# A change to a kernel

A Trainium2 kernel in raw Bass. Each change is traced through the code before it is run; then its result is given, and at the end why.

## The inputs

From the reference program:

~~~python
kernel_name = 'mk_rec_standalone_d1_rec_r8_165e10'
~~~

The reference program's inputs, by name, type and shape:

~~~text
r_dense_x: float32 [2048, 13]
r_sparse_off: int32 [26, 2048]
L0_rec_sparse_idx: int32 [26, 2048]
L0_rec_emb_tables: float32 [26, 12500, 64]
L0_rec_W_bot0: float32 [13, 512]
L0_rec_b_bot0: float32 [512]
L0_rec_W_bot1: float32 [512, 256]
L0_rec_b_bot1: float32 [256]
L0_rec_W_bot2: float32 [256, 64]
L0_rec_b_bot2: float32 [64]
L0_rec_W_top0: float32 [415, 512]
L0_rec_b_top0: float32 [512]
L0_rec_W_top1: float32 [512, 256]
L0_rec_b_top1: float32 [256]
L0_rec_W_top2: float32 [256, 1]
L0_rec_b_top2: float32 [1]
~~~

## The kernel

This version passes the check below.

~~~python
from contextlib import ExitStack
import concourse.bass as bass
from concourse import mybir
F32 = mybir.dt.float32
BF16 = mybir.dt.bfloat16
F16 = mybir.dt.float16
I32 = mybir.dt.int32
ALU = mybir.AluOpType
ACT = mybir.ActivationFunctionType
AX = mybir.AxisListType
P = 128
T = 26
FEA = T + 1
ROWS = 12500
D = 64
B = 2048
NB = B // P
HALF = B // 2
STEPS = 2 * NB - 1
DENSE, H0, H1 = 13, 512, 256
Y0, Y1 = 512, 256
CH = 256
NCH = B // CH
HCH = CH // 2
QUAD = 4
FPAD = 32
PAD = FPAD - FEA
NJ = (T - PAD + QUAD - 1) // QUAD
SUB = 4
UNITS = HCH // (SUB * QUAD)
GB = 2 * SUB * QUAD
BANK = 512
BEATS = 8
ROWS_LEFT = NB + NB // 2 - 1
LAG = NB - 2
def build(nc, off, idx, tables, xT, Wb0, bb0, Wb1, bb1, Wb2, bb2, Wt0, bt0, Wt1, bt1, Wt2, bt2, out):
    with ExitStack() as ctx:
        def sb(name, shape, dt=F32):
            return ctx.enter_context(nc.sbuf_tensor(name, shape, dt))
        def sem(name):
            return ctx.enter_context(nc.semaphore(name))
        featT = sb("featT", [P, FEA * HALF])
        wt0 = sb("wt0", [P, NJ, Y0])
        z = sb("z", [P, 2, NJ, 2, HCH])
        x_sb = sb("x_sb", [DENSE, B])
        still = sb("still", [P, 2, GB, FPAD])
        moving = sb("moving", [P, 2, GB // QUAD, 2, QUAD, T])
        NR = NB * D
        loop = sb("loop", [P, 2 * NR + 16 * P + NR])
        ge_lo = sb("ge_lo", [P, NB, P], BF16)
        eq_hi = sb("eq_hi", [P, NB, NB], BF16)
        lt_hi = sb("lt_hi", [P, NB, NB], BF16)
        lo_all = sb("lo_all", [P, (T + 1) * NB], F16)
        hi_all = sb("hi_all", [P, (T + 1) * NB], F16)
        lo_slot = sb("lo_slot", [P, NB])
        idx_all = sb("idx_all", [P, (T + 2) * NB], I32)
        idx_slot = sb("idx_slot", [P, 2, NB], I32)
        seg = sb("seg", [P, 2, NB])
        k_row = sb("k_row", [1, T * 32], I32)
        ident = sb("ident", [P, P])
        iota_l = sb("iota_l", [P, P], BF16)
        ones = sb("ones", [P, P], BF16)
        zeros = sb("zeros", [P, P], BF16)
        iota_h = sb("iota_h", [P, NB])
        bag_base = sb("bag_base", [P, NB])
        wt2 = sb("wt2", [P, Y1 // P])
        bias = sb("bias", [P, 16])
        cb0, cb1, cb2, ct0, ct1, ct2 = 0, 4, 6, 7, 11, 13
        def parts(tile, *widths):
            at, found = 0, []
            for w in widths:
                found.append(tile[:, at:at + w])
                at += w
            return found
        rows, member, pooled = parts(loop, 2 * NR, 16 * P, NR)
        rows = rows.rearrange("p (a r) -> p a r", a=2)
        member = member.rearrange("p (s b) -> p s b", b=P)
        top0, top1, wt1, y_out = parts(loop, Y0 // P * CH, Y1 // P * CH, Y0 // P * Y1, 2 * CH)
        top0 = top0.rearrange("p (m c) -> p m c", c=CH)
        top1 = top1.rearrange("p (m c) -> p m c", c=CH)
        wt1 = wt1.rearrange("p (k n) -> p k n", n=Y1)
        early = z[:, :, :, :, :].rearrange("p s n h b -> p (s n h b)")
        wb0, wb1, wb2, hid0 = parts(early, H0, H0 // P * H1, H1 // P * D, H0 // P * CH)
        hid1 = still[:, :, :, :].rearrange("p s b f -> p (s b f)")[:, 0:H1 // P * CH]
        wb1 = wb1.rearrange("p (k n) -> p k n", n=H1)
        wb2 = wb2.rearrange("p (k n) -> p k n", n=D)
        hid0 = hid0.rearrange("p (m c) -> p m c", c=CH)
        hid1 = hid1.rearrange("p (m c) -> p m c", c=CH)
        wb0 = wb0[0:DENSE, :]
        late = featT[:, (FEA - 8) * HALF:]
        TN = T * NB
        PW = STEPS + LAG
        (thr_raw, thr_i, lo_i, hi_i, idx_raw, idx_base, passed, block_end, k_of_step, k_int, off0, thr) = parts(
            late, B, TN, TN, TN, TN, TN, (NB - 1) * PW, NB, 32, 32, 1, B + 1)
        thr_raw, thr_i, lo_i, hi_i, idx_raw, idx_base, k_int = (
            x.bitcast(I32) for x in (thr_raw, thr_i, lo_i, hi_i, idx_raw, idx_base, k_int))
        thr_raw, passed, k_of_step, k_int, off0, thr = (x[0:T, :] for x in (thr_raw, passed, k_of_step, k_int, off0, thr))
        ps = ctx.enter_context(nc.psum_tensor("ps", [P, 8 * BANK], F32))
        def bank(n, k=1):
            return ps[:, n * BANK:(n + k) * BANK]
        COUNTS = bank(3)[:, 0:NB]
        ACC = (0, 4)
        off_in, idx_in, w_in, x_in = sem("off_in"), sem("idx_in"), sem("w_in"), sem("x_in")
        top_in = sem("top_in")
        consts_ready = sem("consts_ready")
        pool_step = sem("pool_step")
        dve_step = sem("dve_step")
        idx_ready = sem("idx_ready")
        thr_ready = sem("thr_ready")
        thr_turned = sem("thr_turned")
        digit_ready = sem("digit_ready")
        hot_ready = sem("hot_ready")
        counts_ready = sem("counts_ready")
        seg_ready = sem("seg_ready")
        kint_ready = sem("kint_ready")
        krow_in = sem("krow_in")
        slot_ready = sem("slot_ready")
        rows_in = [[sem(f"rows_in_{par}{h}") for h in "ab"] for par in ("even_", "odd_")]
        member_ready = sem("member_ready")
        member_used = sem("member_used")
        acc_read = sem("acc_read")
        turned = sem("turned")
        turned_read = sem("turned_read")
        mlp_made = sem("mlp_made")
        mlp_read = sem("mlp_read")
        zeros_ready = sem("zeros_ready")
        staged = sem("staged")
        gram_made = sem("gram_made")
        gram_act = sem("gram_act")
        gram_dve = sem("gram_dve")
        spare_act = sem("spare_act")
        spare_dve = sem("spare_dve")
        x_placed = sem("x_placed")
        top_made = sem("top_made")
        top_read = sem("top_read")
        out_done = [sem("out_done_a"), sem("out_done_b")]
        pool_held, dve_held, pe_held = sem("pool_held"), sem("dve_held"), sem("pe_held")
        block = ctx.enter_context(nc.Block())
        def stair_registers(engine_type, t):
            _, ks = nc.values_load_multi_w_load_instructions(
                k_row[0:1, bass.ds(t * 32, STEPS)], engines=(engine_type,), min_val=0, max_val=NB - 1,
                skip_runtime_bounds_check_because="k is a count of at most 15 blocks")
            return [nc.s_assert_within(k, max(0, s - NB + 1), min(NB - 1, s),
                                       skip_runtime_bounds_check_because="the staircase stays within the blocks")
                    for s, k in enumerate(ks)]
        def beat_steps(u):
            return range(4 * u, min(4 * u + 4, STEPS))
        def each_chunk(engine, do):
            do(0, 0, True, False)
            with engine.Fori(0, NCH // 2 - 1) as i:
                do(2 * i + 1, 1, False, False)
                do(2 * i + 2, 0, False, False)
            do(NCH - 1, 1, False, True)
        def copy_unit(eng, copy, cs, spare, done, c, slot, u):
            unit, par, col = UNITS * c + u, u % 2, u * SUB * QUAD
            eng.wait_ge(gram_made, unit + 5)
            banks = ps[:, (4 + 2 * par) * BANK:(6 + 2 * par) * BANK].rearrange("p (g h j) -> p h g j", h=2, g=SUB)
            def z_of(bag):
                return z[:, slot, :, :, col + bag:col + SUB * QUAD:QUAD].rearrange("p n h g -> p h g n")
            for bag in cs:
                last = copy(z_of(bag)[0:FPAD], banks[32 * bag:32 * bag + 32, :, :, bag * T:bag * T + NJ])
            last.then_inc(spare, 1)
            for m in (1, 2, 3, 0):
                if m == 0:
                    eng.wait_ge(spare, unit + 1)
                r = FPAD if m else FEA
                n = len(range(1 + PAD + m, FEA, QUAD))
                for bag in cs:
                    first = bag * T + PAD + m
                    last = copy(z_of(bag)[32 * m:32 * m + r, :, :, 0:n],
                                banks[32 * bag:32 * bag + r, :, :, first:first + (n - 1) * QUAD + 1:QUAD])
            last.then_inc(done, 1)
        def bags_of(at, rows_of, first, end):
            return featT[rows_of, first * HALF:end * HALF].rearrange("p (f b) -> p b f", b=HALF)[
                :, bass.ds(at, GB)]
        def stage_still(copy, at, slot, first, end):
            copy(still[:, slot, :, first:end], bags_of(at, slice(0, P), first, end))
            if first == 0:
                copy(still[:, slot, :, FEA:], bags_of(at, slice(0, P), 0, PAD))
        def stage_moving(copy, at, slot, half, first, end):
            first = max(first, 1)
            rows_of = slice(D * half, D * half + D)
            return copy(moving[rows_of, slot, :, half, :, first - 1:end - 1],
                        bags_of(at, rows_of, first, end).rearrange("p (g b) f -> p g b f", b=QUAD))
        def gram_unit(c, u):
            pe, unit = nc.tensor, UNITS * c + u
            if u % 2 == 0:
                pe.wait_ge(staged, UNITS // 2 * c + (u // 2 + 1))
            pe.wait_ge(gram_act, unit + 1)
            pe.wait_ge(gram_dve, unit + 1)
            slot = u // 2 % 2
            for g in range(SUB):
                group = SUB * (u % 2) + g
                at = (4 + 2 * (u % 2)) * BANK + 2 * P * g
                last = pe.matmul(ps[:, at:at + 2 * P].rearrange("p (h j) -> p h j", h=2)[:, :, 0:QUAD * T],
                                 still[:, slot, QUAD * group:QUAD * (group + 1)].rearrange("p b f -> p (b f)"),
                                 moving[:, slot, group].rearrange("p h b f -> p h (b f)"), start=True, stop=True)
            last.then_inc(gram_made, 1)
        MLP_FROM = T // 2 - NCH
        MLP_TILES = (0, 1, 2, 3), (4, 5, 6)
        @block.sync
        def _(sp):
            sp.dma_start(idx_raw, idx).then_inc(idx_in, 16)
            sp.dma_start(thr_raw, off).then_inc(off_in, 16)
            sp.dma_start(x_sb[:, :], xT).then_inc(x_in, 16)
            sp.dma_start(wb0, Wb0).then_inc(x_in, 16)
            sp.dma_start(wb1, Wb1.rearrange("(k p) n -> p k n", p=P)).then_inc(x_in, 16)
            sp.dma_start(wb2, Wb2.rearrange("(k p) n -> p k n", p=P)).then_inc(x_in, 16)
            for col, vec, n, w in ((cb0, bb0, H0, P), (cb1, bb1, H1, P), (cb2, bb2, D, D),
                                   (ct0, bt0, Y0, P), (ct1, bt1, Y1, P), (ct2, bt2, 1, 1)):
                sp.dma_start(bias[0:w, col:col + n // w], vec).then_inc(w_in, 16)
            sp.dma_start(wt2[:, :], Wt2).then_inc(w_in, 16)
            sp.dma_start(wt0[:, :, :], Wt0).then_inc(w_in, 16)
            sp.wait_ge(kint_ready, 1)
            sp.dma_start(k_row[0:1, :].rearrange("a (t s) -> a t s", t=T), k_int).then_inc(krow_in, 16)
            sp.wait_ge(turned_read, T + 2)
            sp.dma_start(wt1, Wt1.rearrange("(k p) n -> p k n", p=P)).then_inc(top_in, 16)
            answer = out.rearrange("a (h c b) -> a c h b", h=2, c=NCH)
            for c in range(NCH):
                sp.wait_ge(top_read, 7 * (c + 2))
                sp.dma_start(answer[:, c], y_out[0:1, (c % 2) * CH:(c % 2 + 1) * CH].rearrange(
                    "a (h b) -> a h b", h=2)).then_inc(out_done[c % 2], 16)
            for done in out_done:
                sp.wait_ge(done, 16 + 16 * NCH // 2)
        W_IN = 8 * 16
        @block.gpsimd
        def _(pool):
            g = nc.gpsimd
            small = dict(channel_multiplier=0, allow_small_or_imprecise_dtypes=True)
            g.iota(idx_base, [[ROWS, T], [0, NB]], base=0, channel_multiplier=0).then_inc(consts_ready, 1)
            g.memset(ident[:, :], 0.0).then_inc(pool_step, 1)
            pool.wait_ge(pool_step, 1)
            g.affine_select(out=ident[:, :], in_=ident[:, :], compare_op=ALU.not_equal, fill=1.0, base=0,
                            pattern=[[-1, P]], channel_multiplier=1).then_inc(consts_ready, 1)
            g.iota(block_end, [[P, NB]], base=P, **small).then_inc(consts_ready, 1)
            g.iota(iota_l[:, :], [[1, P]], base=0, **small).then_inc(consts_ready, 1)
            g.iota(iota_h[:, :], [[1, NB]], base=0, **small).then_inc(consts_ready, 1)
            g.iota(bag_base[:, :], [[P, NB]], base=0, **small).then_inc(consts_ready, 1)
            g.memset(ones[:, :], 1.0).then_inc(consts_ready, 1)
            g.memset(zeros[:, :], 0.0).then_inc(consts_ready, 1)
            table_rows = tables.rearrange("t r d -> (t r) d")
            with pool.Fori(0, T // 2) as it:
                for par in range(2):
                    for h in range(2):
                        pool.wait_ge(slot_ready, 4 * it + 2 * par + h + 1)
                        pool.sem_inc(pool_held, 1)
                        for k in range(h * NB // 2, (h + 1) * NB // 2):
                            g.indirect_dma_start(
                                rows[:, par, k * D:(k + 1) * D], None, table_rows,
                                bass.IndirectOffsetOnAxis(ap=idx_slot[:, par, k:k + 1], axis=0),
                            ).then_inc(rows_in[par][h], 16)
            g.memset(moving[0:D, :, :, 1], 0.0).then_inc(pool_step, 1)
            g.memset(moving[D:P, :, :, 0], 0.0).then_inc(pool_step, 1)
            pool.wait_ge(pool_step, 3)
            pool.wait_ge(mlp_read, 7 * NCH + 1)
            g.memset(z[32:D, :, NJ - 1], 0.0).then_inc(zeros_ready, 1)
        CONSTS = 8
        @block.vector
        def _(dve):
            v = nc.vector
            chain = [0]
            def link(ins):
                chain[0] += 1
                ins.then_inc(dve_step, 1)
                dve.wait_ge(dve_step, chain[0])
            dve.wait_ge(idx_in, 16)
            dve.wait_ge(consts_ready, 1)
            v.memset(idx_all[:, TN:], 0)
            v.tensor_tensor(idx_all[:, 0:TN], idx_raw, idx_base, ALU.add).then_inc(idx_ready, 1)
            v.memset(pooled, 0.0).then_inc(acc_read, 1)
            dve.wait_ge(off_in, 16)
            v.memset(lo_all[:, TN:], 0.0)
            v.memset(hi_all[:, TN:], 0.0)
            v.memset(thr[:, 0:1], 0.0)
            v.memset(thr[:, B:B + 1], float(B))
            v.tensor_copy(off0, thr_raw[:, 0:1])
            link(v.tensor_copy(thr[:, 1:B], thr_raw[:, 1:B]))
            s = B // 2
            while s:
                n = B // (2 * s)
                mid = thr[:, s:s + (n - 1) * 2 * s + 1:2 * s]
                left = thr[:, 0:(n - 1) * 2 * s + 1:2 * s]
                right = thr[:, 2 * s:2 * s + (n - 1) * 2 * s + 1:2 * s]
                link(v.tensor_tensor(mid, mid, left, ALU.max))
                link(v.tensor_tensor(mid, mid, right, ALU.min))
                s //= 2
            link(v.tensor_scalar(off0, off0, 0.0, None, ALU.max))
            v.tensor_tensor(thr[:, 0:1], off0, thr[:, 1:2], ALU.min).then_inc(thr_ready, 1)
            dve.wait_ge(consts_ready, CONSTS)
            table = passed.rearrange("p (k j) -> p k j", k=NB - 1)
            v.memset(table[:, :, 0:LAG + 1], 0.0)
            v.memset(table[:, :, LAG + NB:], 1.0)
            starts = thr[:, P:B:P].rearrange("p (k j) -> p k j", k=1).broadcast_to([T, NB - 1, NB - 1])
            ends = block_end[0:T, 0:NB - 1].rearrange("p (k j) -> p k j", j=1).broadcast_to([T, NB - 1, NB - 1])
            link(v.tensor_tensor(table[:, :, LAG + 1:LAG + NB], starts, ends, ALU.is_ge))
            diagonal = passed[:, LAG:LAG + (NB - 1) * (PW - 1)].rearrange("p (k s) -> p s k", k=NB - 1)
            v.memset(k_int, 0)
            link(v.tensor_reduce(k_of_step[:, 0:STEPS], diagonal[:, 0:STEPS, :], AX.X, ALU.add))
            v.tensor_copy(k_int[:, 0:STEPS], k_of_step[:, 0:STEPS]).then_inc(kint_ready, 1)
            dve.wait_ge(thr_turned, 1)
            link(v.tensor_copy(thr_i.rearrange("p (t c) -> p c t", t=T),
                               bank(0)[:, 0:TN].rearrange("p (c t) -> p c t", t=T)))
            link(v.tensor_scalar(lo_i, thr_i, P - 1, None, ALU.bitwise_and))
            link(v.tensor_scalar(hi_i, thr_i, 7, None, ALU.arith_shift_right))
            link(v.tensor_copy(lo_all[:, 0:TN], lo_i))
            link(v.tensor_copy(hi_all[:, 0:TN], hi_i))
            def digits(t):
                hi = hi_all[:, bass.ds(t * NB, NB)].rearrange("p (c h) -> p c h", h=1).broadcast_to([P, NB, NB])
                io = iota_h[:, :].rearrange("p (c h) -> p c h", c=1).broadcast_to([P, NB, NB])
                v.tensor_tensor(eq_hi[:, :, :], hi, io, ALU.is_equal)
                v.tensor_tensor(lt_hi[:, :, :], hi, io, ALU.is_lt)
                v.tensor_copy(lo_slot[:, :], lo_all[:, bass.ds(t * NB, NB)]).then_inc(digit_ready, 1)
                dve.wait_ge(digit_ready, t + 1)
                dve.sem_inc(dve_held, 1)
            def low_digit(c):
                return v.tensor_scalar(ge_lo[:, c, :], iota_l[:, :], lo_slot[:, c:c + 1], None, ALU.is_ge)
            def find_seg(par, t):
                dve.wait_ge(counts_ready, t + 1)
                v.tensor_scalar(seg[:, par, :], COUNTS, -1.0, None, ALU.add).then_inc(seg_ready, 1)
            digits(0)
            for c in range(NB):
                last = low_digit(c)
            last.then_inc(hot_ready, 1)
            find_seg(0, 0)
            def table_sums(par, t):
                ks = stair_registers(mybir.EngineType.DVE, t)
                dve.wait_ge(seg_ready, t + 1)
                dve.sem_inc(dve_held, 1)
                for u in range(BEATS):
                    s1 = beat_steps(u)[-1]
                    seen = STEPS * t + STEPS + (s1 - 16) + 1 if s1 >= 16 else STEPS * t + min(s1 + 16, STEPS - 1) + 1
                    dve.wait_ge(member_used, seen)
                    dve.sem_inc(dve_held, 1)
                    for s in beat_steps(u):
                        last = v.tensor_scalar(member[:, s % 16, :], iota_l[:, :], bag_base[:, bass.ds(ks[s] * -1 + s, 1)],
                                               seg[:, par, bass.ds(ks[s], 1)], ALU.add, ALU.is_equal)
                    last.then_inc(member_ready, 1)
                    if u == 0:
                        digits(t + 1)
                    for c in range(4 * u, min(4 * u + 4, NB)):
                        last = low_digit(c)
                    if u == 3:
                        last.then_inc(hot_ready, 1)
                find_seg(1 - par, t + 1)
            dve.wait_ge(krow_in, 16)
            with dve.Fori(0, T // 2) as it:
                for par in range(2):
                    table_sums(par, 2 * it + par)
            def stage(at, slot, first=0, end=FEA):
                stage_still(v.tensor_copy, at, slot, first, end)
                for half in range(2):
                    last = stage_moving(v.tensor_copy, at, slot, half, first, end)
                if end == FEA:
                    last.then_inc(staged, 1)
            dve.wait_ge(mlp_read, 7 * NCH + 1)
            dve.wait_ge(turned_read, T + 1)
            for batch in range(2):
                stage(GB * batch, batch, 0, T)
            dve.wait_ge(turned_read, T + 2)
            for batch in range(2):
                stage(GB * batch, batch, T)
            def chunk(c, slot, first, last):
                if not first:
                    dve.wait_ge(top_made, 7 * c - 3)
                for u in range(UNITS):
                    if u % 2 == 0 and not (first and u == 0) and not (last and u == UNITS - 2):
                        dve.wait_ge(gram_made, UNITS * c + u + 4)
                        stage(HCH * c + GB * (u // 2 + 1), (u // 2 + 1) % 2)
                    copy_unit(dve, v.tensor_copy, (3,), spare_dve, gram_dve, c, slot, u)
            each_chunk(dve, chunk)
        @block.scalar
        def _(act):
            a = nc.scalar
            def hand_indices(par, t, h):
                w = NB // 2
                a.copy(idx_slot[:, par, h * w:(h + 1) * w],
                       idx_all[:, bass.ds(t * NB + h * w, w)]).then_inc(slot_ready, 1)
            def mlp_tile(c, half, i):
                act.wait_ge(mlp_made, 7 * c + 7 * NCH // 2 * half + i + 1)
                src = bank(6 + i % 2)[:, 0:CH]
                if i < 4:
                    a.activation(hid0[:, i, :], src, ACT.Relu, bias=bias[:, cb0 + i:cb0 + i + 1]).then_inc(mlp_read, 1)
                elif i < 6:
                    a.activation(hid1[:, i - 4, :], src, ACT.Relu,
                                 bias=bias[:, cb1 + i - 4:cb1 + i - 3]).then_inc(mlp_read, 1)
                else:
                    a.activation(featT[D * half:D * half + D, bass.ds(c * CH, CH)], src[0:D, :],
                                 ACT.Relu, bias=bias[0:D, cb2:cb2 + 1]).then_inc(mlp_read, 1)
            def copy_turned(par, t):
                act.wait_ge(turned, t + 1)
                a.copy(featT[:, bass.ds(t * HALF, HALF)], bank(ACC[par], 2)).then_inc(turned_read, 1)
            def table(par, t, tile=None):
                tiles = MLP_TILES[par] if tile else ()
                for i in tiles[:1]:
                    tile(i)
                copy_turned(1 - par, t)
                for i in tiles[1:3]:
                    tile(i)
                act.wait_ge(member_used, t * STEPS + STEPS + ROWS_LEFT)
                hand_indices(par, t + 2, 0)
                for i in tiles[3:]:
                    tile(i)
                act.wait_ge(member_used, t * STEPS + 2 * STEPS)
                hand_indices(par, t + 2, 1)
                a.copy(pooled.rearrange("p (j h d) -> p h j d", h=2, d=D),
                       bank(ACC[par], 2).rearrange("p (h j d) -> p h j d", h=2, d=D)).then_inc(acc_read, 1)
            act.wait_ge(idx_ready, 1)
            for par in range(2):
                for h in range(2):
                    hand_indices(par, par, h)
            act.wait_ge(w_in, W_IN)
            act.wait_ge(thr_turned, 1)
            with act.Fori(0, MLP_FROM) as it:
                for par in range(2):
                    table(par, 2 * it + par)
            for half in range(2):
                with act.Fori(0, NCH // 2) as c:
                    for par in range(2):
                        table(par, 2 * c + (2 * MLP_FROM + NCH * half + par), lambda i: mlp_tile(c, half, i))
            copy_turned(1, T)
            def top_tile(c, slot, i):
                act.wait_ge(top_made, 7 * c + i + 8)
                if i < 4:
                    a.activation(top0[:, i, :], bank(i)[:, 0:CH], ACT.Relu,
                                 bias=bias[:, ct0 + i:ct0 + i + 1]).then_inc(top_read, 1)
                elif i < 6:
                    a.activation(top1[:, i - 4, :], bank(i - 4)[:, 0:CH], ACT.Relu,
                                 bias=bias[:, ct1 + i - 4:ct1 + i - 3]).then_inc(top_read, 1)
                else:
                    act.wait_ge(out_done[slot], 8 * c + (16 - 8 * slot))
                    a.activation(y_out[0:1, slot * CH:(slot + 1) * CH], bank(2)[0:1, 0:CH], ACT.Sigmoid,
                                 bias=bias[0:1, ct2:ct2 + 1]).then_inc(top_read, 1)
            def chunk(c, slot, first, last):
                if not first:
                    act.wait_ge(top_made, 7 * c - 3)
                for u in range(UNITS):
                    copy_unit(act, a.copy, (0, 1, 2), spare_act, gram_act, c, slot, u)
                    if u == UNITS - 2:
                        for half in range(2):
                            x = a.copy(z[D:P, slot, NJ - 1, half, :],
                                       featT[D * half:D * half + D, bass.ds(c * HCH, HCH)])
                        x.then_inc(x_placed, 1)
                    if u and not first:
                        top_tile(c - 1, 1 - slot, u - 1)
            each_chunk(act, chunk)
            for i in range(7):
                top_tile(NCH - 1, 1, i)
        @block.tensor
        def _(pe):
            mm = nc.tensor.matmul
            pe.sem_inc(member_used, STEPS)
            pe.sem_inc(turned_read, 1)
            pe.sem_inc(mlp_read, 1)
            pe.sem_inc(gram_made, 4)
            pe.sem_inc(gram_act, 2)
            pe.sem_inc(gram_dve, 2)
            pe.sem_inc(top_made, 7)
            pe.sem_inc(top_read, 7)
            pe.sem_inc(out_done[0], 16)
            pe.sem_inc(out_done[1], 16)
            pe.wait_ge(consts_ready, CONSTS)
            pe.wait_ge(thr_ready, 1)
            for c in range(NB):
                last = nc.tensor.transpose(bank(0)[:, c * T:(c + 1) * T], thr[:, c * P:(c + 1) * P], ident[0:T, 0:T])
            last.then_inc(thr_turned, 1)
            def count(t):
                pe.wait_ge(hot_ready, t + 1)
                for c in range(NB):
                    mm(COUNTS, ones[:, :], lt_hi[:, c, :], start=(c == 0), stop=False)
                for c in range(NB):
                    last = mm(COUNTS, ge_lo[:, c, :], eq_hi[:, c, :], start=False, stop=(c == NB - 1))
                last.then_inc(counts_ready, 1)
            count(0)
            def top_tile(c, slot, i):
                zc = z[:, slot].rearrange("p n h b -> p n (h b)")
                if i == 0:
                    pe.wait_ge(x_placed, c + 1)
                    pe.wait_ge(gram_act, UNITS * c + (UNITS + 2))
                    pe.wait_ge(gram_dve, UNITS * c + (UNITS + 2))
                if i < 4:
                    pe.wait_ge(top_read, 7 * c + (5, 6, 7, 4)[i])
                    dst = bank(i)[:, 0:CH]
                    pairs = [(wt0[:, n, i * P:(i + 1) * P], zc[:, n]) for n in range(NJ)]
                else:
                    pe.wait_ge(top_read, 7 * c + (11, 11, 13)[i - 4])
                    if i < 6:
                        dst = bank(i - 4)[:, 0:CH]
                        pairs = [(wt1[:, k, (i - 4) * P:(i - 3) * P], top0[:, k, :]) for k in range(Y0 // P)]
                    else:
                        dst = bank(2)[0:1, 0:CH]
                        pairs = [(wt2[:, k:k + 1], top1[:, k, :]) for k in range(Y1 // P)]
                for k, (weights, columns) in enumerate(pairs):
                    last = mm(dst, weights, columns, start=(k == 0), stop=(k == len(pairs) - 1))
                last.then_inc(top_made, 1)
            def mlp_tile(c, half, i):
                n7 = 7 * c + 7 * NCH // 2 * half
                pe.wait_ge(mlp_read, n7 + (1, 1, 2, 3, 5, 5, 7)[i])
                if i < 4:
                    pe.sem_inc(pe_held, 1)
                dst = bank(6 + i % 2)[:, 0:CH]
                if i < 4:
                    mm(dst, wb0[:, i * P:(i + 1) * P], x_sb[:, bass.ds(half * HALF + c * CH, CH)],
                       start=True, stop=True).then_inc(mlp_made, 1)
                elif i < 6:
                    for k in range(H0 // P):
                        last = mm(dst, wb1[:, k, (i - 4) * P:(i - 3) * P], hid0[:, k, :],
                                  start=(k == 0), stop=(k == H0 // P - 1))
                    last.then_inc(mlp_made, 1)
                else:
                    for k in range(H1 // P):
                        last = mm(dst[0:D, :], wb2[:, k, :], hid1[:, k, :], start=(k == 0), stop=(k == H1 // P - 1))
                    last.then_inc(mlp_made, 1)
            def turn(par, t):
                pe.wait_ge(acc_read, t + 1)
                for j in range(NB // 2):
                    last = nc.tensor.transpose(bank(ACC[par], 2)[:, j * P:(j + 1) * P],
                                               pooled[:, j * P:(j + 1) * P], ident[:, :])
                last.then_inc(turned, 1)
            def table(par, it, t, tile=None):
                ks = stair_registers(mybir.EngineType.PE, t)
                acc = ACC[par]
                pe.wait_ge(turned_read, t + 1)
                for h in range(2):
                    mm(bank(acc + h)[:, 0:D], zeros[:, :], zeros[:, 0:D], start=True, stop=False, skip_group_check=True)
                pe.wait_ge(rows_in[par][0], 128 * it + 128)
                for u in range(BEATS):
                    if u == 2:
                        turn(1 - par, t)
                        pe.wait_ge(rows_in[par][1], 128 * it + 128)
                    pe.wait_ge(member_ready, t * BEATS + u + 1)
                    for s in beat_steps(u):
                        mm(ps[:, bass.ds(ks[s] * -D + (s * D + acc * BANK), D)], member[:, s % 16, :],
                           rows[:, par, bass.ds(ks[s] * D, D)], start=False, stop=(s == STEPS - 1),
                           skip_group_check=True).then_inc(member_used, 1)
                    if u == 5:
                        count(t + 1)
                    if tile and u % 2 == 0 and u // 2 < len(MLP_TILES[par]):
                        tile(MLP_TILES[par][u // 2])
            pe.wait_ge(krow_in, 16)
            pe.wait_ge(x_in, 64)
            pe.wait_ge(w_in, W_IN)
            with pe.Fori(0, MLP_FROM) as it:
                for par in range(2):
                    table(par, it, 2 * it + par)
            for half in range(2):
                it0 = MLP_FROM + NCH // 2 * half
                with pe.Fori(0, NCH // 2) as c:
                    for par in range(2):
                        table(par, c + it0, 2 * c + (2 * it0 + par), lambda i: mlp_tile(c, half, i))
            turn(1, T)
            pe.wait_ge(zeros_ready, 1)
            def chunk(c, slot, first, last):
                for u in range(UNITS):
                    gram_unit(c, u)
                    if u and not first:
                        top_tile(c - 1, 1 - slot, u - 1)
                if first:
                    pe.wait_ge(top_in, 16)
            each_chunk(pe, chunk)
            for i in range(7):
                top_tile(NCH - 1, 1, i)
_INS = ["off", "idx", "tables", "xT", "Wb0", "bb0", "Wb1", "bb1", "Wb2", "bb2", "Wt0", "bt0", "Wt1", "bt1", "Wt2", "bt2"]
def kernel(r_dense_x, r_sparse_off, L0_rec_sparse_idx, L0_rec_emb_tables, L0_rec_W_bot0, L0_rec_b_bot0,
           L0_rec_W_bot1, L0_rec_b_bot1, L0_rec_W_bot2, L0_rec_b_bot2, L0_rec_W_top0, L0_rec_b_top0,
           L0_rec_W_top1, L0_rec_b_top1, L0_rec_W_top2, L0_rec_b_top2):
    import numpy as np
    import concourse.bacc as bacc
    from concourse.bass_utils import run_bass_kernel_spmd as run
    def column(vec, w):
        return np.ascontiguousarray(np.asarray(vec).reshape(-1, w).T)
    w0 = np.asarray(L0_rec_W_top0)
    wt0 = np.zeros((P, NJ, Y0), w0.dtype)
    row = D
    for i in range(FEA):
        for j in range(i + 1, FEA):
            n, m = divmod(j - 1 - PAD, QUAD)
            at = (32 * m + i, n) if j > PAD else (FEA + i, j - 1)
            wt0[at] = w0[row]
            row += 1
    wt0[D:P, NJ - 1] = w0[0:D]
    data = {
        "off": np.asarray(r_sparse_off),
        "idx": np.ascontiguousarray(np.asarray(L0_rec_sparse_idx).reshape(T, NB, P).transpose(2, 0, 1).reshape(P, T * NB)),
        "tables": np.asarray(L0_rec_emb_tables),
        "xT": np.ascontiguousarray(np.asarray(r_dense_x).T),
        "Wb0": np.asarray(L0_rec_W_bot0), "bb0": column(L0_rec_b_bot0, P),
        "Wb1": np.asarray(L0_rec_W_bot1), "bb1": column(L0_rec_b_bot1, P),
        "Wb2": np.asarray(L0_rec_W_bot2), "bb2": column(L0_rec_b_bot2, D),
        "Wt0": wt0, "bt0": column(L0_rec_b_top0, P),
        "Wt1": np.asarray(L0_rec_W_top1), "bt1": column(L0_rec_b_top1, P),
        "Wt2": column(L0_rec_W_top2, P), "bt2": column(L0_rec_b_top2, 1),
    }
    nc = bacc.Bacc("TRN2", target_bir_lowering=False, num_devices=1)
    args = [nc.dram_tensor(n, data[n].shape, mybir.dt.from_np(data[n].dtype), kind="ExternalInput").ap() for n in _INS]
    out = nc.dram_tensor("out", (1, B), F32, kind="ExternalOutput").ap()
    build(nc, *args, out)
    result = run(nc, [data], core_ids=[0])
    return result.results[0]["out"].reshape(B)
~~~

## The check

Each version is built for the chip and then run in the instruction-level simulator with its race detector on. The run must end, and the outputs must be finite and agree with the reference within bounds. A version can fail by a data race, a semaphore race, a deadlock, NaN or inf, wrong values, a read of memory that it has not written, or a refusal by the build. The simulator fills memory that was never written with NaN and refuses most reads of bytes that still belong to an earlier tile.

## Change 1, to the kernel above

~~~diff
--- before.py
+++ after.py
@@ -43,6 +43,7 @@
         wt0 = sb("wt0", [P, NJ, Y0])
         z = sb("z", [P, 2, NJ, 2, HCH])
         x_sb = sb("x_sb", [DENSE, B])
+        hid1 = sb("hid1", [P, H1 // P, CH])
         still = sb("still", [P, 2, GB, FPAD])
         moving = sb("moving", [P, 2, GB // QUAD, 2, QUAD, T])
         NR = NB * D
@@ -81,11 +82,9 @@
         wt1 = wt1.rearrange("p (k n) -> p k n", n=Y1)
         early = z[:, :, :, :, :].rearrange("p s n h b -> p (s n h b)")
         wb0, wb1, wb2, hid0 = parts(early, H0, H0 // P * H1, H1 // P * D, H0 // P * CH)
-        hid1 = still[:, :, :, :].rearrange("p s b f -> p (s b f)")[:, 0:H1 // P * CH]
         wb1 = wb1.rearrange("p (k n) -> p k n", n=H1)
         wb2 = wb2.rearrange("p (k n) -> p k n", n=D)
         hid0 = hid0.rearrange("p (m c) -> p m c", c=CH)
-        hid1 = hid1.rearrange("p (m c) -> p m c", c=CH)
         wb0 = wb0[0:DENSE, :]
         late = featT[:, (FEA - 8) * HALF:]
         TN = T * NB
@@ -198,6 +197,7 @@
             last.then_inc(gram_made, 1)
         MLP_FROM = T // 2 - NCH
         MLP_TILES = (0, 1, 2, 3), (4, 5, 6)
+        LAST_TILES = (0, 1, 2, 3), (4,)
         @block.sync
         def _(sp):
             sp.dma_start(idx_raw, idx).then_inc(idx_in, 16)
@@ -252,6 +252,7 @@
             g.memset(moving[0:D, :, :, 1], 0.0).then_inc(pool_step, 1)
             g.memset(moving[D:P, :, :, 0], 0.0).then_inc(pool_step, 1)
             pool.wait_ge(pool_step, 3)
+            pool.sem_inc(zeros_ready, 1)
             pool.wait_ge(mlp_read, 7 * NCH + 1)
             g.memset(z[32:D, :, NJ - 1], 0.0).then_inc(zeros_ready, 1)
         CONSTS = 8
@@ -352,7 +353,6 @@
                     last = stage_moving(v.tensor_copy, at, slot, half, first, end)
                 if end == FEA:
                     last.then_inc(staged, 1)
-            dve.wait_ge(mlp_read, 7 * NCH + 1)
             dve.wait_ge(turned_read, T + 1)
             for batch in range(2):
                 stage(GB * batch, batch, 0, T)
@@ -389,8 +389,7 @@
             def copy_turned(par, t):
                 act.wait_ge(turned, t + 1)
                 a.copy(featT[:, bass.ds(t * HALF, HALF)], bank(ACC[par], 2)).then_inc(turned_read, 1)
-            def table(par, t, tile=None):
-                tiles = MLP_TILES[par] if tile else ()
+            def table(par, t, tiles=(), tile=None):
                 for i in tiles[:1]:
                     tile(i)
                 copy_turned(1 - par, t)
@@ -414,10 +413,15 @@
                 for par in range(2):
                     table(par, 2 * it + par)
             for half in range(2):
-                with act.Fori(0, NCH // 2) as c:
+                with act.Fori(0, NCH // 2 - half) as c:
                     for par in range(2):
-                        table(par, 2 * c + (2 * MLP_FROM + NCH * half + par), lambda i: mlp_tile(c, half, i))
+                        table(par, 2 * c + (2 * MLP_FROM + NCH * half + par), MLP_TILES[par],
+                              lambda i: mlp_tile(c, half, i))
+            for par in range(2):
+                table(par, T - 2 + par, LAST_TILES[par], lambda i: mlp_tile(NCH // 2 - 1, 1, i))
+            mlp_tile(NCH // 2 - 1, 1, 5)
             copy_turned(1, T)
+            mlp_tile(NCH // 2 - 1, 1, 6)
             def top_tile(c, slot, i):
                 act.wait_ge(top_made, 7 * c + i + 8)
                 if i < 4:
@@ -516,7 +520,7 @@
                     last = nc.tensor.transpose(bank(ACC[par], 2)[:, j * P:(j + 1) * P],
                                                pooled[:, j * P:(j + 1) * P], ident[:, :])
                 last.then_inc(turned, 1)
-            def table(par, it, t, tile=None):
+            def table(par, it, t, tiles=(), tile=None):
                 ks = stair_registers(mybir.EngineType.PE, t)
                 acc = ACC[par]
                 pe.wait_ge(turned_read, t + 1)
@@ -534,8 +538,8 @@
                            skip_group_check=True).then_inc(member_used, 1)
                     if u == 5:
                         count(t + 1)
-                    if tile and u % 2 == 0 and u // 2 < len(MLP_TILES[par]):
-                        tile(MLP_TILES[par][u // 2])
+                    if u % 2 == 0 and u // 2 < len(tiles):
+                        tile(tiles[u // 2])
             pe.wait_ge(krow_in, 16)
             pe.wait_ge(x_in, 64)
             pe.wait_ge(w_in, W_IN)
@@ -544,11 +548,16 @@
                     table(par, it, 2 * it + par)
             for half in range(2):
                 it0 = MLP_FROM + NCH // 2 * half
-                with pe.Fori(0, NCH // 2) as c:
+                with pe.Fori(0, NCH // 2 - half) as c:
                     for par in range(2):
-                        table(par, c + it0, 2 * c + (2 * it0 + par), lambda i: mlp_tile(c, half, i))
+                        table(par, c + it0, 2 * c + (2 * it0 + par), MLP_TILES[par], lambda i: mlp_tile(c, half, i))
+            for par in range(2):
+                table(par, T // 2 - 1, T - 2 + par, LAST_TILES[par], lambda i: mlp_tile(NCH // 2 - 1, 1, i))
+            mlp_tile(NCH // 2 - 1, 1, 5)
             turn(1, T)
+            mlp_tile(NCH // 2 - 1, 1, 6)
             pe.wait_ge(zeros_ready, 1)
+            pe.wait_ge(mlp_read, 7 * NCH + 1)
             def chunk(c, slot, first, last):
                 for u in range(UNITS):
                     gram_unit(c, u)
@@ -556,6 +565,7 @@
                         top_tile(c - 1, 1 - slot, u - 1)
                 if first:
                     pe.wait_ge(top_in, 16)
+                    pe.wait_ge(zeros_ready, 2)
             each_chunk(pe, chunk)
             for i in range(7):
                 top_tile(NCH - 1, 1, i)
~~~

### Trace

1. The hunks, in order.
 - `hid1 = sb("hid1", [P, H1 // P, CH])`: a new SBUF tensor. The alias of `hid1` onto `still` goes, with its rearrange.
 - `LAST_TILES = (0, 1, 2, 3), (4,)`: a new tile schedule for tables 24 and 25.
 - Pool: `pool.sem_inc(zeros_ready, 1)` before the z memset, so `zeros_ready` ends at 2.
 - DVE: `dve.wait_ge(mlp_read, 7 * NCH + 1)` before staging is removed.
 - ACT: `table` takes `tiles`; the second loop has 3 trips; tables 24 and 25 are unrolled; tile 5 stands before `copy_turned(1, T)` and tile 6 after.
 - PE: the same split; tile 5 before `turn(1, T)`, tile 6 after; new waits for `mlp_read` 57 and, at the end of chunk 0, `zeros_ready` 2.

2. Space. `hid1` adds 2·256·4 = 2048 B per partition. Large tensors: featT 110592, wt0 12288, z 12288, x_sb 8192, still 8192, moving 13312 and loop 20480 make 185344. The small ones (ge_lo 4096, eq_hi and lt_hi 1024, digits 1792, idx_all 1792, slots and seg 256, k_row 3328, constants and ident 1408, wt2 and bias 72) add 13768. The total is 199112, and 201160 with the new tensor. The Trainium skill's SBUF page gives about 208 KiB (212992 B) usable, so about 11 KiB remain. The shape [128, 2, 256] suits `hid1[:, i - 4, :]` and `hid1[:, k, :]`; ACT tiles 4 and 5 write both halves before PE tile 6 reads them.

3. Trip counts. MLP_FROM = 5, so tables 0..9 have no tiles. Half 0 has c = 0..3, tables 10..17. Half 1 has c = 0..2, tables 18..23 on both engines, with PE `it` = 9..11. The unrolled pair has t = 24, 25 and `it` = 12, so `rows_in` waits at 128·12 + 128 = 1664, the count of the thirteenth trip. `hand_indices` reaches t + 2 = 27, inside the 28 groups of `idx_all`. Eight groups of seven tiles remain: `mlp_made` ends at 56, `mlp_read` at 57 counting PE's initial 1.

4. Can the new tail deadlock? For c = 3, half = 1 the base n7 is 49. PE tile 0 in table 24 waits for `mlp_read` 50, reached by tile 6 of c = 2, which ACT does in table 23. Tiles 1, 2, 3 wait for 50, 51, 52; ACT takes 0, 1, 2 and 3 in table 24. PE tile 4, at u = 0 of table 25, needs 54: four reads done. ACT tile 4 waits for `mlp_made` 54, then `copy_turned(0, 25)` waits for `turned` 26 from PE at u = 2. ACT ends table 25 by copying pooled, which brings `acc_read` to 27.
 PE tile 5 needs 54, already reached, and gives `mlp_made` 55. ACT tile 5 takes it. PE `turn(1, T)` needs `acc_read` 27, which ACT gave before its tile 5. PE tile 6 needs `mlp_read` 56, given by ACT tile 5 before ACT waits for `turned` 27. ACT then copies the turn and takes tile 6. Each wait looks back at something already issued, so no cycle appears.

5. PSUM banks in the tail. Tile 4 uses bank 6, tile 5 bank 7, tile 6 bank 6. ACT meanwhile reads banks 4 and 5 for pooled and for the turn. Tile 5 over bank 7: its last reader was tile 3, counted in 54. Tile 6 over bank 6: its last reader was tile 4, counted in 56. Gram unit 0 takes banks 4 and 5, unit 1 takes 6 and 7; `pe.wait_ge(mlp_read, 7 * NCH + 1)` stands before both, and ACT's tile 6 read comes after its copy of banks 4 and 5. ScalarE's queue is strict FIFO by the Trainium skill's PSUM page. `staged` also follows `turned_read` 28. No overlap remains.

6. Does DVE stage too early without its wait? Writes first: `still` no longer holds hid1, so PE tile 6 cannot lose its operand there. DVE's writes to `moving` take rows 0..63 with half 0 and rows 64..127 with half 1; Pool's zeros take the opposite halves.
 Reads next: both early batches read columns 0..63 of features 0..25. Feature 0 comes from MLP tile 6, and columns 0..255 of half 1 belong to c = 0, handled by ACT in table 19. `turned_read` starts at 1 and gains one per table, so T + 1 = 27 is the copy in table 25, writing feature 25. All features 0..25 and the tile 6 results of c = 0..2 precede it on ACT.
 What is still pending is c = 3, half 1: rows 64..127, feature 0, columns 768..1023. The staged pattern steps by HALF between features and takes 32 columns at 0 or 32, so those bytes are never touched, though they lie between its first and last address. By bytes there is no conflict. Feature 26 is read only after `turned_read` 28.

7. Later staging. Columns 768..1023 of feature 0 are first needed near chunk 6. The first staging in chunk 0 is at u = 2, waiting for `gram_made` 6, that is 4 + two units, and PE issued those behind `mlp_read` 57. ACT's copy of x into z at u = 6 waits for gram units too, so its own tile 6 write has landed.

8. z, which holds wb0, wb1, wb2 and hid0. Copy units write z only after `gram_made` 5, behind PE's wait for 57, which implies that every MLP matmul has finished. Pool's memset keeps its own wait for 57. It now may run beside chunk 0's copies: is any byte shared? It writes rows 32..63, n = 5, both slots. The copies write rows 0..31 with n = 0..5, and rows 32..127 with n = 0..4 (`len(range(7, 27, 4))` = 5). The x copy takes rows 64..127 at n = 5. Chunk 1, which uses slot 1, begins after `pe.wait_ge(zeros_ready, 2)`. The bytes are disjoint, and the zeros land before top tile 0 reads n = 5.

9. Two increments of `zeros_ready`. Pool does the `sem_inc` after `pool.wait_ge(pool_step, 3)`, so both moving memsets have completed (1 + 2). The memset's increment comes later on the same engine, behind another wait. Value 1 always means moving is zeroed, value 2 always means z is too. PE needs 1 before gram unit 0, and 2 does not depend on any gram, so chunk 0 cannot stall.

10. Leftovers. SP loads wt1 at `turned_read` 28 into `loop`, bytes of rows and member; on PE the delayed tiles read only z and hid1. The unrolled `stair_registers` use constant offsets 768 and 800 in `k_row`, ending by 831 of 832. No operand of a new kind reaches any engine.

11. Weighing. No fault was found. The riskiest access is DVE's early read of featT beside ACT's last tile 6; `dve.wait_ge(turned_read, T + 1)` with ACT's order covers the columns used, and the pending columns are disjoint. A residual doubt is whether the detector judges the strided read by exact bytes. The forecast is a pass.

Verdict before the run: it passes the check (chance of passing: 86 in 100).

### Result

The version passed the check.

## Why change 1 passed

A near version failed with a data race:

~~~text
PsumBankConflict: PSUM bank conflict (core 0): PE WRITE(ps) and the earlier Activation READ(ps) both use PSUM bank 6, partitions 0-31, and nothing orders them: the earlier instruction is Activation instruction #165 and engine PE is only synchronized with Activation instructions through #164.
Prior Instruction I-2319 : ACT Activation wait:S[mlp_made]>=56 out=[dt.float32@featT_set+1770240:[[27648, 64], [1, 256]]] in=[dt.float32@ps_set+3072:[[4096, 64], [1, 256]], dt.float32@bias_set+6:[[16, 64], [1, 1]], 1, 0] func=ActivationFunctionType.Relu  update:S[mlp_read]++1
[cut]
~~~

From that version to this one:

~~~diff
--- before.py
+++ after.py
@@ -558,4 +558,5 @@
             mlp_tile(NCH // 2 - 1, 1, 6)
             pe.wait_ge(zeros_ready, 1)
+            pe.wait_ge(mlp_read, 7 * NCH + 1)
             def chunk(c, slot, first, last):
                 for u in range(UNITS):
~~~

The weakest place is bank 6 between the last bottom-MLP tile and the gram. ACT's last `mlp_tile(NCH // 2 - 1, 1, 6)` now follows `copy_turned(1, T)` and reads bank 6. PE's gram unit 1 writes banks 6 and 7.

Unit 1's own waits do not help: `gram_act` and `gram_dve` start at 2 and unit 1 asks for 2. `staged` follows `turned_read` 28, which covers ACT only through that copy. `zeros_ready` 1 is now raised before Pool's wait for 57, and DVE's wait for 57 is gone; in the earlier kernel these two ordered the gram after the MLP. What remains is `pe.wait_ge(mlp_read, 7 * NCH + 1)`: 1 + 56 = 57, reached only when tile 6 has been read.

The near version differs by that line alone. Its message names I-2319, which waits for `mlp_made` 56, reads `ps` at element 3072 = 6 · 512 and writes `featT` at 64 · 27648 + 768. That is this tile 6, rows 64 to 127, from column 768. "only synchronized with Activation instructions through #164" fits the copy just before it. The PE write is likely gram unit 1; the printed part gives no id for it.

The rule comes from the message and the PSUM page: two engines in one bank and quadrant must be ordered.

On a chip. No chip run of this version is shown, and a pass in the simulator leaves that open.

The trace in hindsight. The forecast was right. Step 5 decided it: gram unit 1 takes banks 6 and 7, and the PE wait for 57 stands before it. The near run confirms that exact hazard. The byte total 201160, the wait values 50, 50, 51, 52, 54, 54, 56 and the disjoint z ranges in step 8 all recount. The pass settles step 11's doubt for the checker: it accepts DVE's strided read of columns 0 to 63 beside ACT's pending write to columns 768 to 1023. Step 5 mentions `staged` after `turned_read` 28 as well; the near run shows that this alone does not cover tile 6.

To carry over. When an increment is moved earlier or a wait is removed, list every later access that it ordered indirectly. Here, check that the first PE write to each reused PSUM bank still follows the last ACT read of it, since waits met by initial increments order nothing.
